# A change to a kernel

A Trainium2 kernel in raw Bass. Each change is traced through the code before it is run; then its result is given, and at the end why.

## The inputs

From the reference program:

~~~python
kernel_name = 'mk_flamingo_gated_d1_seqx_r2_54b98f'
~~~

The reference program's inputs, by name, type and shape:

~~~text
x: float32 [32, 256, 512]
ctx_1024: float32 [32, 256, 512]
g_xattn: float32 [1]
g_ffn: float32 [1]
L0_xattn_Wq: float32 [512, 512]
L0_xattn_bq: float32 [512]
L0_xattn_Wk: float32 [512, 512]
L0_xattn_bk: float32 [512]
L0_xattn_Wv: float32 [512, 512]
L0_xattn_bv: float32 [512]
L0_xattn_Wo: float32 [512, 512]
L0_xattn_bo: float32 [512]
L0_ffn_clip_x: float32 [1]
L0_ffn_clip_down: float32 [1]
L0_ffn_w_gate: float32 [1408, 512]
L0_ffn_w_up: float32 [1408, 512]
L0_ffn_w_down: float32 [512, 1408]
~~~

## The kernel

This version passes the check below. Parts that the changes do not touch are left out, as marked.

~~~python
from contextlib import ExitStack
import concourse.bass as bass
from concourse import mybir
F32 = mybir.dt.float32
F16 = mybir.dt.float16
I32 = mybir.dt.int32
BF16 = mybir.dt.bfloat16
ALU = mybir.AluOpType
ACT = mybir.ActivationFunctionType
AX_X = mybir.AxisListType.X
RMAX = bass.bass_isa.ReduceOp.max
P = 128
WS = 16.0
# ... lines 14 to 19 left out
def gated_block_kernel(nc, x, ctx, g_xattn, g_ffn, Wq, bq, Wk, bk, Wv, bv, Wo, bo,
                       clip_x, clip_down, w_gate, w_up, w_down, out):
    B, S, D = x.shape
    I = w_gate.shape[0]
    H = 16
    DK = D // H
    G = 2 * S
    NG = B * S // G
    NT = G // P
    KC = D // P
    HPC = P // DK
    IC = I // P
# ... lines 32 to 34 left out
    assert G == 512 and KC == 4 and NT == 4 and I % P == 0 and KH == 2
    SC = WS * WS
# ... lines 37 to 42 left out
    with es:
        sem_names = {}
        def sem(name):
            return es.enter_context(nc.semaphore(name))
        def alloc(stack, name, shape, dt):
            return stack.enter_context(nc.sbuf_tensor(name, shape, dt))
        id32 = alloc(es, "id32", [P, P], F32)
        id16 = alloc(es, "id16", [P, P], F16)
        idb = alloc(es, "idb", [P, P], BF16)
        ones32 = alloc(es, "ones32", [P, P], F32)
        shift2 = alloc(es, "shift2", [P, NG * NT], F32)
        rstd2 = alloc(es, "rstd2", [P, NG * NT], F32)
        amax2 = alloc(es, "amax2", [P, NG * NT], F32)
        small = alloc(es, "small", [P, 64], F32)
# ... lines 57 to 63 stand in the diff
        xh = alloc(p1, "xh", [P, NT, D], F16)
        xl = alloc(p1, "xl", [P, NT, D], F16)
        ch = alloc(p1, "ch", [P, NT, D], F16)
        cl = alloc(p1, "cl", [P, NT, D], F16)
        xT = alloc(p1, "xT", [P, KC, 2, G], F16)
        cT = alloc(p1, "cT", [P, KC, 2, G], F16)
        wT = [alloc(p1, f"w{n}T", [P, KC, 2, D], F16) for n in "qkvo"]
        parts = alloc(p1, "parts", [P, KC, 4, G], F16)
        stacks = alloc(p1, "stacks", [P, 2, H, G], F16)
        qst, kst = stacks[:, 0, :, :], stacks[:, 1, :, :]
        v = alloc(p1, "v", [P, NT, D], F32)
        pr = alloc(p1, "pr", [P, 4, 2, KH, S], F32)
        o32 = alloc(p1, "o32", [P, 2, S], F32)
        rs = alloc(p1, "rs", [P, 2, S], F32)
        oh = alloc(p1, "oh", [P, KC, G], F16)
        ol = alloc(p1, "ol", [P, KC, G], F16)
# ... lines 80 to 87 stand in the diff
        bst2 = alloc(p1, "bst2", [P, NT, 6], F32)
        mv2 = alloc(p1, "mv2", [P, NT, 2], F32)
        r2 = alloc(p1, "r2", [P, NT], F32)
        am2 = alloc(p1, "am2", [P, NT], F32)
        ve = alloc(p1, "ve", [P, 2, NT], F32)
        rt = alloc(p1, "rt", [P, 2, NT], F32)
        nw = alloc(p1, "nw", [P, 2, 3, NT], F32)
        mx = alloc(p1, "mx", [P, H, 2, KH], F32)
        mT = alloc(p1, "mT", [H * 2 * KH, P], F16)
        onesP = alloc(p1, "onesP", [P, DK], F32)
        p1.close()
# ... lines 99 to 104 left out
        csb = alloc(p2, "csb", [P, D], F32)
        wgT = alloc(p2, "wgT", [P, KC, I], BF16)
        wuT = alloc(p2, "wuT", [P, KC, I], BF16)
        wdT = alloc(p2, "wdT", [P, IC, D], BF16)
        diag = alloc(p2, "diag", [P, KC, P], F32)
        amaxh = alloc(p2, "amaxh", [P, NG * IC], F32)
        x2 = alloc(p2, "x2", [P, 2, NT, D], F32)
        xq = alloc(p2, "xq", [P, NT, D], BF16)
        hres = alloc(p2, "hres", [P, 2, IC * G], F32)
        xqT = alloc(p2, "xqT", [P, 2, KC, G], BF16)
# ... lines 115 to 117 left out
        pbs = [es.enter_context(nc.psum_tensor(f"bank{n}", [P, 512], F32)) for n in range(4, 8)]
        spair = [es.enter_context(nc.psum_tensor(f"spair{n}", [P, 2, 512], F32)) for n in range(2)]
        obank = pbs[0]
        pj = pbs[1:4]
# ... lines 122 to 125 left out
        bias_in = sem("bias_in")
        tanh_done = sem("tanh_done")
        const_done = sem("const_done")
# ... lines 129 to 154 left out
        stacked = [sem(f"stacked{c}") for c in range(KC)]
# ... lines 156 to 167 left out
        v_mm = sem("v_mm")
        v_ready = sem("v_ready")
        o_mm = sem("o_mm")
        res_in = sem("res_in")
        res_bias = sem("res_bias")
        x1_ready = sem("x1_ready")
        x1_stored = sem("x1_stored")
        x1_stats = sem("x1_stats")
        x1_mv = sem("x1_mv")
# ... lines 177 to 182 stand in the diff
        fw_inv = sem("fw_inv")
        fw_round = sem("fw_round")
        fw_top = sem("fw_top")
        fw_int = sem("fw_int")
        fw_turned = sem("fw_turned")
        gate_up_ready = sem("gate_up_ready")
        down_ready = sem("down_ready")
        diag_ready = sem("diag_ready")
# ... lines 191 to 222 left out
        def wait(eng, sem, value, alone=False):
            if isinstance(value, int):
                if value > 0:
                    eng.wait_ge(sem, value)
                return
            eng.wait_ge(sem, value)
            if alone:
                eng.sem_inc(waits_passed, 1)
        block = es.enter_context(nc.Block())
        pr_flat = pr[:, :, :, :, :].rearrange("p a b c q -> p (a b c q)")
        pr_parts = pr_flat[:, NT * D:2 * NT * D].bitcast(F16)
        w_buf = (xres[:, :, :], ndev[:, :, :], v[:, :, :], pr_flat[:, 0:NT * D].rearrange("p (t d) -> p t d", t=NT))
        w_hb = (oh[:, :, :], pr_parts[:, 0:NT * D].rearrange("p (t d) -> p t d", t=NT))
        w_lb = (ol[:, :, :], pr_parts[:, NT * D:2 * NT * D].rearrange("p (t d) -> p t d", t=NT))
# ... lines 237 to 239 left out
        ffn_src = [b.rearrange("p (t d) -> p t d", t=nt) for b, nt in ((hb[:, 0, :], IC), (hb[:, 1, :], IC), (hres[:, 0, :], KC))]
        y = yh[:, 0:2 * NT * D].rearrange("p (a t d) -> p a t d", a=2, t=NT)
        y_bf = yh[:, :].bitcast(BF16)
        ffn_int = [b.rearrange("p (t d) -> p t d", t=nt) for b, nt in ((w_ints[:, 0, :], IC), (w_ints[:, 1, :], IC), (y_bf[:, 0:IC * G], KC))]
        ffn_tiles = (IC, IC, KC)
# ... lines 245 to 256 left out
        @block.sync
        def _(sp):
            for m in range(2):
                sp.dma_start(w_buf[m], w_nat[m]).then_inc(w_in[m], 16)
            sp.dma_start(xbuf[:, :, :], xg[0]).then_inc(x_in, 16)
            sp.dma_start(small[:, GX:GX + 1], g_xattn.partition_broadcast(P)).then_inc(small_in, 16)
            sp.dma_start(small[:, GF:GF + 1], g_ffn.partition_broadcast(P)).then_inc(small_in, 16)
            sp.dma_start(small[:, CX:CX + 1], clip_x.partition_broadcast(P)).then_inc(small_in, 16)
# ... lines 265 to 271 stand in the diff
            sp.dma_start(w_buf[3], w_nat[3]).then_inc(w_in[3], 16)
            def load_x(n):
                wait(sp, x_hi, n, alone=True)
                wait(sp, x_lo, n, alone=True)
                sp.dma_start(xbuf[:, :, :], xg[n]).then_inc(x_in, 16)
            def load_c(n):
                wait(sp, c_hi, n, alone=True)
                wait(sp, c_lo, n, alone=True)
                sp.dma_start(cbuf[:, :, :], cg[n]).then_inc(c_in, 16)
            def stack(i, j, c):
                wait(sp, qk_hi, i * 8 + 2 * c + 2, alone=True)
                wait(sp, qk_lo, i * 8 + 2 * c + 2, alone=True)
                if j is not None:
# ... lines 285 to 294 left out
            def load_res(j):
                wait(sp, x1_stored, j * 16, alone=True)
                wait(sp, x1_dev, j * NT, alone=True)
                sp.dma_start(xres[:, :, :], xg[j]).then_inc(res_in, 16)
            def store_x1(j):
                wait(sp, x1_ready, j * NT + NT, alone=True)
                sp.dma_start(og[j], xres[:, :, :]).then_inc(x1_stored, 16)
            load_x(1)
            load_c(1)
            for c in range(KC):
# ... lines 305 to 312 left out
            def body(i, j, nxt):
                for c in range(KC):
                    stack(i, j, c)
                if nxt is not None:
                    load_c(nxt)
                    load_x(nxt)
                store_x1(j)
                mrow(i)
                load_res(j + 1)
            with sp.Fori(1, NG - 2) as i:
                body(i, i - 1, i + 2)
            body(NG - 2, NG - 3, None)
            body(NG - 1, NG - 2, None)
            wait(sp, v_mm, NG * NT)
# ... lines 327 to 344 left out
            with sp.Fori(0, NS // 2) as i:
# ... lines 346 to 370 left out
            with sp.Fori(0, (NS - 4) // 2) as i:
# ... lines 372 to 383 left out
        def _(pool):
# ... lines 385 to 396 left out
            def low_parts(n):
                wait(pool, c_hi, n + 1)
                wait(pool, turned, n * 8)
                pool.tensor_tensor(cl[:, :, :], cbuf[:, :, :], ch[:, :, :], ALU.subtract).then_inc(c_lo, 1)
                wait(pool, x_hi, n + 1)
                pool.tensor_tensor(xl[:, :, :], xbuf[:, :, :], xh[:, :, :], ALU.subtract).then_inc(x_lo, 1)
            def root(n, which):
                dst, done = ((rstd, x_rstd), (r2, x1_rstd))[which]
# ... lines 405 to 408 left out
                for step in range(NEWTON):
                    pool.tensor_tensor(a[0], r0, r0, ALU.mult).then_inc(newton[which], 1)
                    wait(pool, newton[which], k + 4 * step + 1)
                    pool.tensor_tensor(a[1], a[0], ve[:, which, :], ALU.mult).then_inc(newton[which], 1)
                    wait(pool, newton[which], k + 4 * step + 2, alone=True)
                    pool.tensor_scalar(a[2], a[1], -0.5, 1.5, ALU.mult, ALU.add).then_inc(newton[which], 1)
                    wait(pool, newton[which], k + 4 * step + 3)
                    if step < NEWTON - 1:
                        pool.tensor_tensor(r0, r0, a[2], ALU.mult).then_inc(newton[which], 1)
                        wait(pool, newton[which], k + 4 * step + 4)
                    else:
                        pool.tensor_tensor(dst[:, :], r0, a[2], ALU.mult).then_inc(done, 1)
            def x_rstds(n):
                root(n, 0)
            def o_low(j, g):
                c, b = g // 2, g % 2
                wait(pool, norm_done, j * NGR + g + 1)
                wait(pool, o_hi, j * NGR + g + 1)
# ... lines 427 to 436 stand in the diff
            low_parts(0)
# ... lines 438 to 447 stand in the diff
                if nxt is not None:
                    low_parts(nxt)
                x1_rstds(j)
            with pool.Fori(1, NG - 1) as i:
                body(i - 1, i + 1)
            body(NG - 2, None)
            body(NG - 1, None)
            pool.wait_ge(m1_part, 1)
            pool.partition_all_reduce(small[:, M1A:M1A + 1], small[:, M1:M1 + 1], P, RMAX).then_inc(m1_all, 1)
            pool.wait_ge(m2_part, 1)
            pool.partition_all_reduce(small[:, M2A:M2A + 1], small[:, M2:M2 + 1], P, RMAX).then_inc(m2_all, 1)
            def add_res(n, r, par):
                wait(pool, r_in[par], r * 16 + 16)
                for t in range(NT):
                    wait(pool, y_scaled, n * NT + t + 1)
                    pool.tensor_tensor(y[:, par, t, :], y[:, par, t, :], x2[:, par, t, :], ALU.add).then_inc(y_ready, 1)
            with pool.Fori(0, NG // 2) as i:
# ... lines 465 to 467 left out
        def _(act):
            def constants():
                act.wait_ge(small_in, 64)
                act.activation(small[:, TGX:TGX + 1], small[:, GX:GX + 1], ACT.Tanh).then_inc(tanh_done, 1)
                act.activation(small[:, TGF:TGF + 1], small[:, GF:GF + 1], ACT.Tanh).then_inc(tanh_done, 1)
                act.activation(small[:, EX:EX + 1], small[:, CX:CX + 1], ACT.Exp, scale=-1.0).then_inc(sig_exp, 1)
                act.activation(small[:, ED:ED + 1], small[:, CD:CD + 1], ACT.Exp, scale=-1.0).then_inc(sig_exp, 1)
            def high_parts(n):
                wait(act, c_in, n * 16 + 16)
                wait(act, turned, n * 8)
                act.activation(ch[:, :, :], cbuf[:, :, :], ACT.Copy).then_inc(c_hi, 1)
                wait(act, x_norm, n * NT + NT)
                act.activation(xh[:, :, :], xbuf[:, :, :], ACT.Copy).then_inc(x_hi, 1)
            def qk_high(i, g):
                c, w = g // 2, g % 2
                wait(act, qk_mm, i * 8 + g + 1)
# ... lines 484 to 489 stand in the diff
                act.activation(pr[:, u % 4, :, :, :].rearrange("p a b q -> p (a b q)"),
                               spair[u % 2][:, :, :].rearrange("p a q -> p (a q)"), ACT.Exp,
                               scale=1.0 / (SC * float(DK) ** 0.5)).then_inc(exp_done, 1)
            def o_high(j, g):
                c, b = g // 2, g % 2
                wait(act, norm_done, j * NGR + g + 1)
                wait(act, v_mm, j * NT + NT)
                act.activation(oh[:, c, b * S:b * S + S], o32[:, g % 2, :], ACT.Copy).then_inc(o_hi, 1)
            def turn_copies(n, ks):
                for k in ks:
                    wait(act, turned, n * 8 + k + 1)
                    dst = xT if k < 4 else cT
                    act.activation(dst[:, k % 4, :, :].rearrange("p a e -> p (a e)"),
                                   pj[(1 + k) % 3][:, :].bitcast(F16), ACT.Copy).then_inc(xT_odd, 1)
            def mT_copy(i):
                wait(act, mT_mm, i + 1)
                wait(act, mrow_in, i * 16)
                act.activation(mT[:, :], obank[0:H * 2 * KH, 0:P], ACT.Copy, scale=-1.0 / SC).then_inc(mT_ready, 1)
            for m in range(4):
                act.wait_ge(w_in[m], 16)
                wait(act, w_turned, 4 * m - 4)
                act.activation(w_hb[m % 2], w_buf[m], ACT.Copy, scale=WS).then_inc(w_hi, 1)
                if m == 1:
# ... lines 513 to 527 stand in the diff
                exps(j, 1)
                if i is not None:
                    qk_high(i, 1)
                for g in range(NGR - 1):
                    exps(j, 2 * g + 2)
                    exps(j, 2 * g + 3)
                    if i is not None and g + 2 < 8:
# ... lines 535 to 542 stand in the diff
                if i is not None:
# ... lines 544 to 553 stand in the diff
                    act.activation(ffn_src[m][:, t, :], ffn_src[m][:, t, :], ACT.Identity,
                                   scale=winv[:, m, t:t + 1], bias=small[:, S1:S1 + 1]).then_inc(fw_round, 1)
            def weight_copies(m):
                for t in range(IC):
                    u = m * IC + t
                    act.wait_ge(fw_turned, u + 1)
                    act.activation((wgT, wuT)[m][:, :, t * P:t * P + P],
                                   pj[u % 3][:, 0:256].bitcast(BF16).rearrange("p (k q) -> p k q", k=KC),
                                   ACT.Copy).then_inc(gate_up_ready, 1)
            weight_round(0)
            weight_round(1)
            weight_copies(0)
            weight_round(2)
            weight_copies(1)
            def silu(n, par, t):
                k = par * IC + t
                wait(act, gu_mm, n * 2 * IC + 2 * t + 1)
                wait(act, h_done, n * IC + t - 1)
                act.activation(sil[:, k % 2, :], spair[k % 2][:, 0, :], ACT.Silu,
                               scale=gsc[:, 0, t:t + 1]).then_inc(silu_done, 1)
            def x_round(n, r, par, t):
                if t == 0:
                    wait(act, f_in[par], r * 16 + 16)
                at = bass.ds(n * NT + t, 1)
                act.activation(x2[:, par, t, :], x2[:, par, t, :], ACT.Identity, scale=rstd2[:, at],
                               bias=shift2[:, at]).then_inc(f_norm, 1)
                wait(act, f_norm, n * NT + t + 1)
                act.activation(x2[:, par, t, :], x2[:, par, t, :], ACT.Identity, scale=small[:, INVX:INVX + 1],
                               bias=small[:, S1:S1 + 1]).then_inc(f_round, 1)
            def f_copies(n, par):
                for s in range(2):
                    wait(act, f_turned, n * 2 + s + 1)
                    act.activation(xqT[:, par, 2 * s:2 * s + 2, :].rearrange("p a e -> p (a e)"),
                                   (pj[0], pj[1])[s][:, :].bitcast(BF16), ACT.Copy).then_inc(f_ready, 1)
            def group(n, par, nxt):
                for t in range(IC):
                    silu(n, par, t)
                    if t < NT and nxt is not None:
                        x_round(*nxt, t)
                    if t == 7 and nxt is not None:
                        f_copies(nxt[0], nxt[2])
# ... lines 595 to 601 left out
            with act.Fori(1, NS // 2) as i:
# ... lines 603 to 607 left out
            def h_round(m, par):
                act.activation(h_read(m, par), h_read(m, par), ACT.Identity, scale=small[:, INVH:INVH + 1],
                               bias=small[:, S1:S1 + 1]).then_inc(hr_done, 1)
            for k, (a, b) in enumerate(PIECES):
                part = h_read(0, 0)[:, a * G:b * G]
                act.activation(part, part, ACT.Identity, scale=small[:, INVH:INVH + 1],
                               bias=small[:, S1:S1 + 1]).then_inc(hr_done if b == IC else hr_first, 1)
            for m in range(1, KEPT):
                h_round(m, m % 2)
            with act.Fori(0, NS // 2) as i:
# ... lines 618 to 620 left out
        @block.vector
        def _(dve):
            dve.memset(onesP[:, :], 1.0 / WS).then_inc(ones_ready, 1)
            dve.memset(ones32[:, :], 1.0).then_inc(ones_ready, 1)
            dve.memset(small[:, S1:S1 + 1], MAGIC).then_inc(ones_ready, 1)
            def constants():
                dve.wait_ge(tanh_done, 2)
                dve.wait_ge(bias_in, 64)
# ... lines 629 to 639 stand in the diff
                dve.wait_ge(w_hi, m + 1)
                wait(dve, w_turned, 4 * m - 4)
                dve.scalar_tensor_tensor(out=w_lb[m % 2], in0=w_buf[m], scalar=WS,
                                         in1=w_hb[m % 2], op0=ALU.mult, op1=ALU.subtract).then_inc(w_lo, 1)
                for k in range(KC):
                    u = 4 * m + k
                    dve.wait_ge(w_turned, u + 1)
                    dve.tensor_copy(wT[m][:, k, :, :].rearrange("p a e -> p (a e)"),
                                    pj[u % 3][:, :].bitcast(F16)).then_inc(w_ready, 1)
            def guess(n, which):
                src, moments = ((mv, x_mv), (mv2, x1_mv))[which]
                wait(dve, moments, n * NT + NT)
                dve.tensor_scalar(ve[:, which, :], src[:, :, 1], EPS, None, ALU.add).then_inc(var_eps[which], 1)
                wait(dve, var_eps[which], n + 1)
                dve.tensor_scalar(rt[:, which, :].bitcast(I32), ve[:, which, :].bitcast(I32), -0.5, RSQRT_BITS,
                                  ALU.mult, ALU.add).then_inc(guessed[which], 1)
# ... lines 656 to 667 left out
            def x_norm_tile(n, t):
# ... lines 669 to 671 left out
                dve.tensor_scalar(xbuf[:, t, :], xbuf[:, t, :], mv[:, t, 0:1], rstd[:, t:t + 1],
                                  ALU.subtract, ALU.mult).then_inc(x_norm, 1)
            def x_prep_norm(n):
                for t in range(NT):
                    x_norm_tile(n, t)
            def turn_copy(n, k, dst, bank):
                wait(dve, turned, n * 8 + k + 1)
                dve.tensor_copy(dst[:, k % 4, :, :].rearrange("p a e -> p (a e)"),
                                pj[bank][:, :].bitcast(F16)).then_inc(xT_even, 1)
            def qk_low(i, g):
                c, w = g // 2, g % 2
# ... lines 683 to 692 stand in the diff
                    wait(dve, o_hi, j * NGR + g - 1)
                    wait(dve, o_lo, j * NGR + g - 1)
                dve.reciprocal(rs[:, g % 2, :], obank[:, S:2 * S]).then_inc(recip_done, 1)
                wait(dve, recip_done, j * NGR + g + 1)
                dve.tensor_tensor(o32[:, g % 2, :], obank[:, 0:S], rs[:, g % 2, :], ALU.mult).then_inc(norm_done, 1)
            def key_max(i, u):
                c, b, half = u // 4, (u // 2) % 2, u % 2
                h = HPC * c + 2 * half
# ... lines 701 to 706 stand in the diff
                dve.scalar_tensor_tensor(out=xres[:, t, :], in0=pj[(t) % 3][:, :],
                                         scalar=small[:, TGX256:TGX256 + 1], in1=xres[:, t, :],
                                         op0=ALU.mult, op1=ALU.add).then_inc(x1_ready, 1)
            def x1_tile_stats(j, t):
                wait(dve, x1_ready, j * NT + t + 1)
                dve.bn_stats(bst2[:, t, :], xres[:, t, :]).then_inc(x1_stats, 1)
            def x1_measure(j):
                for t in range(NT):
                    wait(dve, x1_stats, j * NT + t + 1, alone=True)
                    dve.bn_aggr(mv2[:, t, :], bst2[:, t, :]).then_inc(x1_mv, 1)
                guess(j, 1)
# ... lines 718 to 733 stand in the diff
                dve.tensor_scalar(wsc[:, m, 0:nt], wsc[:, m, 0:nt], 1.0 / QMAX, None, ALU.mult).then_inc(fw_scale, 1)
                dve.wait_ge(fw_scale, m + 1)
                dve.reciprocal(winv[:, m, 0:nt], wsc[:, m, 0:nt]).then_inc(fw_inv, 1)
            def weight_int(m):
                dve.wait_ge(fw_round, sum(ffn_tiles[:m + 1]))
                dve.tensor_scalar(ffn_int[m], ffn_src[m], MAGIC, QMAX, ALU.subtract, ALU.min).then_inc(fw_top, 1)
                dve.wait_ge(fw_top, m + 1)
                dve.tensor_scalar(ffn_int[m], ffn_int[m], -QMAX - 1.0, None, ALU.max).then_inc(fw_int, 1)
            def prep_turns(n, first):
                for k in range(0, 8, 2):
                    turn_copy(n, k, xT if k < 4 else cT, (first + k) % 3)
            weight_parts(0)
            x_prep_stats(0)
            weight_parts(1)
            x_prep_norm(0)
# ... lines 749 to 754 stand in the diff
                if g >= 2:
                    key_max(0, 2 * g - 4)
                    key_max(0, 2 * g - 3)
# ... lines 758 to 771 stand in the diff
                for g in range(NGR - 1):
# ... lines 773 to 778 stand in the diff
                        if g == NT - 1:
                            x_moments(nxt)
                    if i is None and g >= 2:
                        for k in range(5 * (g - 2), min(5 * (g - 1), 2 * IC)):
                            m, t = k // IC, k % IC
                            wait(dve, fw_in[m], 16)
                            dve.tensor_reduce(wsc[:, m, t:t + 1], ffn_src[m][:, t, :], AX_X, ALU.max,
                                              apply_absolute_value=True).then_inc(fw_max, 1)
                if i is not None:
                    key_max(i, 0)
                    key_max(i, 1)
                norm(j, NGR - 1)
                if i is None:
                    weight_scale(0, IC)
# ... lines 793 to 799 stand in the diff
                        key_max(i, 3 + 2 * t)
                for t in range(NT):
                    if t == 2 and i is None:
                        weight_int(0)
                    if t == 3:
                        x1_tile_stats(j, 0)
                        x1_tile_stats(j, 1)
                    x1_tile(j, t)
                    if i is not None and t < 3:
                        key_max(i, 10 + 2 * t)
                        key_max(i, 11 + 2 * t)
                if nxt is not None:
                    prep_turns(nxt, 1)
                x1_tile_stats(j, 2)
                x1_tile_stats(j, 3)
                x1_measure(j)
                if i is None:
                    dve.wait_ge(fw_in[2], 16)
                    dve.tensor_reduce(wsc[:, 2, 0:KC], ffn_src[2], AX_X, ALU.max,
                                      apply_absolute_value=True).then_inc(fw_max, 1)
# ... lines 820 to 837 stand in the diff
            dve.wait_ge(sc_step, 1)
            dve.reciprocal(small[:, INVX:INVX + 1], small[:, SX:SX + 1]).then_inc(sc_step, 1)
            dve.wait_ge(fw_scale, 3)
            dve.tensor_scalar(gsc[:, :, :], wsc[:, 0:2, :], small[:, SX:SX + 1], None, ALU.mult).then_inc(sc_step, 1)
            weight_int(2)
            down_copies()
            for c in range(KC):
                dve.tensor_scalar(diag[:, c, :], id32[:, :], wsc[:, 2, c:c + 1], None, ALU.mult).then_inc(diag_ready, 1)
            dve.wait_ge(sc_step, 3)
            dve.wait_ge(diag_mm, 1)
            dve.tensor_copy(csb[:, :], obank[:, :]).then_inc(colsc_ready, 1)
            def f_limit(n, par, half):
# ... lines 850 to 853 left out
                dve.tensor_scalar(xq[:, part, :], x2[:, par, part, :], MAGIC, QMAX, ALU.subtract,
# ... lines 855 to 858 left out
            def h_tile(n, par, t):
# ... lines 860 to 862 left out
                dve.scalar_tensor_tensor(out=h_place(n, par)[:, t * G:t * G + G], in0=spair[k % 2][:, 1, :],
                                         scalar=gsc[:, 1, t:t + 1], in1=sil[:, k % 2, :],
                                         op0=ALU.mult, op1=ALU.mult).then_inc(h_done, 1)
            def h_measure(n, par, t):
                wait(dve, h_done, n * IC + t + 1)
                dve.tensor_reduce(amaxh[:, bass.ds(n * IC + t, 1)], h_place(n, par)[:, t * G:t * G + G], AX_X,
                                  ALU.max, apply_absolute_value=True).then_inc(h_max, 1)
            def group(n, par, r, nxt):
                wait(dve, h_out[par], r * 16)
                for t in range(IC):
# ... lines 873 to 875 left out
                    if nxt is not None:
                        if t in (2, 4):
                            f_limit(*nxt, t // 2 - 1)
                        if t == 5:
                            f_floor(nxt[0])
# ... lines 881 to 886 left out
            with dve.Fori(1, NS // 2) as i:
# ... lines 888 to 892 left out
            dve.tensor_reduce(small[:, M2:M2 + 1], amaxh[:, :], AX_X, ALU.max).then_inc(m2_part, 1)
            dve.wait_ge(m2_all, 1)
            dve.tensor_scalar(small[:, SH:SH + 1], small[:, M2A:M2A + 1], small[:, SIGD:SIGD + 1], 1.0 / QMAX,
                              ALU.mult, ALU.mult).then_inc(sc_step, 1)
            dve.wait_ge(sc_step, 4)
            dve.reciprocal(small[:, INVH:INVH + 1], small[:, SH:SH + 1]).then_inc(sc_step, 1)
            dve.wait_ge(colsc_ready, 1)
            dve.tensor_scalar(csb[:, :], csb[:, :], small[:, SH:SH + 1], small[:, TGF:TGF + 1],
                              ALU.mult, ALU.mult).then_inc(sc_step, 1)
            def h_quant(n, r, par):
                wait(dve, hr_done, n + 1)
                wait(dve, d_mm, (n - 1) * NT)
                dve.tensor_scalar(hq[par], h_read(n, par), MAGIC, QMAX, ALU.subtract, ALU.min).then_inc(ht_done, 1)
                wait(dve, ht_done, n + 1)
                dve.tensor_scalar(hq[par], hq[par], -QMAX - 1.0, None, ALU.max).then_inc(hq_ready, 1)
            def y_tile(n, r, par, t):
                wait(dve, d_mm, n * NT + t + 1)
                wait(dve, y_out[par], r * 16)
                dve.tensor_tensor(y[:, par, t, :], pbs[t][:, :], csb[:, :], ALU.mult).then_inc(y_scaled, 1)
# ... lines 912 to 915 left out
            for k, (a, b) in enumerate(PIECES):
# ... lines 917 to 919 left out
                dve.tensor_scalar(part, h_read(0, 0)[:, a * G:b * G], MAGIC, QMAX, ALU.subtract,
# ... lines 921 to 927 left out
            with dve.Fori(KEPT // 2, NG // 2 - 1) as i:
# ... lines 929 to 936 left out
        def _(pe):
# ... lines 938 to 940 left out
            for m in range(4):
                pe.wait_ge(w_hi, m + 1)
                pe.wait_ge(w_lo, m + 1)
                for k in range(KC):
                    u = 4 * m + k
                    wait(pe, w_ready, u - 2)
                    dst = pj[u % 3][:, :].bitcast(F16)
                    for s, src in enumerate((w_hb[m % 2], w_lb[m % 2])):
                        for t in range(NT):
                            last = pe.transpose(dst[:, s * D + t * P:s * D + t * P + P],
# ... lines 951 to 953 left out
            def turn(n, k, bank):
# ... lines 955 to 962 left out
                dst = pj[bank][:, :].bitcast(F16)
# ... lines 964 to 968 left out
            def three(dst, pairs):
                n = len(pairs)
                for k, (a, b) in enumerate(pairs):
                    pe.matmul(dst, a[0], b[0], start=(k == 0), stop=False)
                    pe.matmul(dst, a[0], b[1], start=False, stop=False)
                    last = pe.matmul(dst, a[1], b[0], start=False, stop=(k == n - 1))
                return last
            def qk(i, g):
# ... lines 977 to 983 left out
                three(pj[g % 3][:, :],
                      [([wT[w][:, k, s, c * P:c * P + P] for s in range(2)], [src[:, k, s, :] for s in range(2)])
                       for k in range(KC)]).then_inc(qk_mm, 1)
            def vproj(i, t):
                if t < 3:
                    wait(pe, qk_lo, i * 8 + 6 + t)
                else:
                    wait(pe, v_ready, i * NT + 1)
                three(pj[(2 + t) % 3][:, :],
                      [([cT[:, k, s, t * P:t * P + P] for s in range(2)], [wT[2][:, k, s, :] for s in range(2)])
                       for k in range(KC)]).then_inc(v_mm, 1)
            def oproj(j, t, i):
# ... lines 996 to 998 left out
                if t < 3 and i is not None:
                    wait(pe, v_ready, i * NT + 2 + t)
# ... lines 1001 to 1004 left out
                three(pj[t % 3][:, :],
                      [([w_[:, k, t * P:t * P + P] for w_ in (oh, ol)], [wT[3][:, k, s, :] for s in range(2)])
                       for k in range(KC)]).then_inc(o_mm, 1)
# ... lines 1008 to 1023 left out
            def turn_max(i):
                wait(pe, max_done, i * NU + NU, alone=True)
                wait(pe, norm_done, i * NGR, alone=True)
                pe.transpose(obank[0:H * 2 * KH, 0:P], mx[:, :, :, :].rearrange("p h b q -> p (h b q)"),
# ... lines 1028 to 1045 left out
            def pv(j, g):
                c, b = g // 2, g % 2
                wait(pe, exp_done, j * NU + 2 * g + 2, alone=True)
                if g == 0:
                    wait(pe, v_ready, j * NT + NT, alone=True)
# ... lines 1051 to 1053 left out
                for ones in (False, True):
                    for kh in range(KH):
                        for a in range(HPC):
                            h = HPC * c + a
                            at = S if ones else 0
                            last = pe.matmul(obank[DK * a:DK * a + DK, at:at + S],
# ... lines 1060 to 1067 left out
                    else:
                        wait(pe, (xT_even, xT_odd)[(k - 3) % 2], n * 4 + (k - 3) // 2 + 1)
                    turn(n, k, (1 + k) % 3)
            turns(0, range(8), (w_ready, 14))
            for g in range(8):
                qk(0, g)
                if g >= 2:
                    max_pair(0, g - 2)
            for t in range(NT):
# ... lines 1077 to 1083 stand in the diff
                if i is not None:
                    qk(i, 0)
                score(j, 0)
                score(j, 1)
                if i is not None:
                    qk(i, 1)
                for g in range(NGR - 1):
                    score(j, 2 * g + 2)
                    pv(j, g)
                    score(j, 2 * g + 3)
                    if i is not None and g + 2 < 8:
                        qk(i, g + 2)
                if i is not None:
                    max_pair(i, 0)
                pv(j, NGR - 1)
                for t in range(NT):
                    if i is not None:
                        vproj(i, t)
                        max_pair(i, 1 + t)
                for t in range(NT):
                    oproj(j, t, i)
                    if i is not None and t < 3:
                        max_pair(i, 5 + t)
                if nxt is not None:
                    turns(nxt, range(TM), (x1_ready, j * NT + 2))
                if i is not None:
                    turn_max(i)
                if nxt is not None:
                    turns(nxt, range(TM, 8), (x1_ready, j * NT + 2))
            with pe.Fori(1, NG - 1) as i:
                body(i, i - 1, i + 1)
            body(NG - 1, NG - 2, None)
            body(None, NG - 1, None)
            pe.wait_ge(x1_ready, NG * NT)
            for m in range(3):
                src = ffn_int[m]
                pe.wait_ge(fw_int, m + 1)
                for t in range(IC):
# ... lines 1122 to 1126 left out
                    dst = pj[u % 3][:, 0:256].bitcast(BF16)
                    for k in range(KC):
# ... lines 1129 to 1131 left out
            pe.wait_ge(diag_ready, KC)
            for c in range(KC):
                last = pe.matmul(obank[:, c * P:c * P + P], ones32[:, :], diag[:, c, :], start=True, stop=True)
            last.then_inc(diag_mm, 1)
            pe.wait_ge(down_ready, IC)
            def f_turn(n):
                wait(pe, f_int, n + 1)
                wait(pe, f_ready, n * 2)
                for s in range(2):
                    dst = pj[s][:, :].bitcast(BF16)
# ... lines 1142 to 1146 left out
            def gate_up(n, par, t):
# ... lines 1148 to 1151 left out
                for s, w in enumerate((wgT, wuT)):
                    if s == 1:
                        wait(pe, h_done, n * IC + t - 1)
                    for kc in range(KC):
                        last = pe.matmul(spair[k % 2][:, s, :], w[:, kc, t * P:t * P + P], xqT[:, par, kc, :],
                                         start=(kc == 0), stop=(kc == KC - 1))
                    last.then_inc(gu_mm, 1)
            def group(n, par, nxt):
                for t in range(IC):
                    gate_up(n, par, t)
                    if t == 7 and nxt is not None:
                        f_turn(nxt)
# ... lines 1164 to 1166 left out
            with pe.Fori(1, NS // 2) as i:
# ... lines 1168 to 1188 left out
            with pe.Fori(1, NG // 2) as i:
# ... lines 1190 to 1210 left out
~~~

## The check

Each version is built for the chip and then run in the instruction-level simulator with its race detector on. The run must end, and the outputs must be finite and agree with the reference within bounds. A version can fail by a data race, a semaphore race, a deadlock, NaN or inf, wrong values, a read of memory that it has not written, or a refusal by the build. The simulator fills memory that was never written with NaN and refuses most reads of bytes that still belong to an earlier tile.

## Change 1, to the kernel above

~~~diff
--- before.py
+++ after.py
@@ -57,7 +57,7 @@
         def col(k):
             return small[:, k:k + 1]
         (GX, GF, CX, CD, TGX, TGX256, TGF, M1, M1A, SIGX, SIGD, SX, INVX, M2, M2A, SH, INVH,
-         CDN, EX, ED, EX1, ED1, S1, S2) = range(24)
+         CDN, EX, ED, EX1, ED1, S1, S2, TGX16) = range(25)
         p1 = ExitStack()
         xbuf = alloc(p1, "xbuf", [P, NT, D], F32)
         cbuf = alloc(p1, "cbuf", [P, NT, D], F32)
@@ -80,8 +80,8 @@
         xres = alloc(p1, "xres", [P, NT, D], F32)
         ndev = alloc(p1, "ndev", [P, NT, D], F32)
         tgbo = alloc(p1, "tgbo", [P, D], F32)
-        bvb = alloc(p1, "bvb", [P, D], F32)
-        bqk = alloc(p1, "bqk", [P, 2, KC], F32)
+        bvr = alloc(p1, "bvr", [P, 2, KC, P], F16)
+        bqk = alloc(p1, "bqk", [P, 3, KC], F32)
         bst = alloc(p1, "bst", [P, NT, 6], F32)
         mv = alloc(p1, "mv", [P, NT, 2], F32)
         rstd = alloc(p1, "rstd", [P, NT], F32)
@@ -177,6 +177,11 @@
         x1_rstd = sem("x1_rstd")
         x1_dev = sem("x1_dev")
         x1_max = sem("x1_max")
+        x1_shift = sem("x1_shift")
+        bv_hi = sem("bv_hi")
+        bv_lo = sem("bv_lo")
+        bo_mm = sem("bo_mm")
+        bo_ready = sem("bo_ready")
         fw_in = [sem(f"fw_in{m}") for m in range(3)]
         fw_max = sem("fw_max")
         fw_scale = sem("fw_scale")
@@ -265,7 +270,7 @@
             sp.dma_start(small[:, CD:CD + 1], clip_down.partition_broadcast(P)).then_inc(small_in, 16)
             sp.dma_start(bqk[:, 0, :], bq.rearrange("(c p) -> p c", p=P), allow_slow_non_contiguous=True).then_inc(bias_in, 16)
             sp.dma_start(bqk[:, 1, :], bk.rearrange("(c p) -> p c", p=P), allow_slow_non_contiguous=True).then_inc(bias_in, 16)
-            sp.dma_start(bvb[:, :], bv.partition_broadcast(P)).then_inc(bias_in, 16)
+            sp.dma_start(bqk[:, 2, :], bv.rearrange("(c p) -> p c", p=P), allow_slow_non_contiguous=True).then_inc(bias_in, 16)
             sp.dma_start(tgbo[:, :], bo.partition_broadcast(P)).then_inc(bias_in, 16)
             sp.dma_start(w_buf[2], w_nat[2]).then_inc(w_in[2], 16)
             sp.dma_start(cbuf[:, :, :], cg[0]).then_inc(c_in, 16)
@@ -427,10 +432,9 @@
                 wait(pool, v_mm, j * NT + NT)
                 pool.tensor_tensor(ol[:, c, b * S:b * S + S], o32[:, g % 2, :], oh[:, c, b * S:b * S + S],
                                    ALU.subtract).then_inc(o_lo, 1)
-            def residual(j):
+            def residual(j, t):
                 wait(pool, res_in, j * 16 + 16)
-                for t in range(NT):
-                    pool.tensor_tensor(xres[:, t, :], xres[:, t, :], tgbo[:, :], ALU.add).then_inc(res_bias, 1)
+                pool.tensor_tensor(xres[:, t, :], xres[:, t, :], tgbo[:, :], ALU.add).then_inc(res_bias, 1)
             def x1_rstds(j):
                 root(j, 1)
             x_rstds(0)
@@ -438,10 +442,11 @@
             pool.wait_ge(x_lo, 1)
             x_rstds(1)
             low_parts(1)
-            pool.wait_ge(const_done, 5)
+            pool.wait_ge(bo_ready, 1)
             def body(j, nxt):
-                residual(j)
                 for g in range(NGR):
+                    if g >= NT:
+                        residual(j, g - NT)
                     o_low(j, g)
                     if g == 3 and nxt is not None:
                         x_rstds(nxt)
@@ -484,6 +489,14 @@
                 wait(act, stacked[c], i * STK)
                 act.activation(parts[:, c, 2 * w, :], pj[g % 3][:, :], ACT.Identity,
                                bias=bqk[:, w, c:c + 1]).then_inc(qk_hi, 1)
+            def v_copy(i, t):
+                wait(act, v_mm, i * NT + t + 1)
+                act.activation(v[:, t, :], pj[(2 + t) % 3][:, :], ACT.Copy, scale=1.0 / WS).then_inc(v_ready, 1)
+            def spread(j, t):
+                wait(act, x1_shift, 2 * j + 2)
+                wait(act, x1_max, j * NT)
+                at = bass.ds(j * NT + t, 1)
+                act.activation(ndev[:, t, :], xres[:, t, :], ACT.Abs, scale=rstd2[:, at], bias=shift2[:, at]).then_inc(x1_dev, 1)
             def exps(j, u):
                 wait(act, s_mm, j * NU + u + 1)
                 wait(act, pv_mm, j * NGR + u // 2 - 1 + 2)
@@ -513,15 +526,17 @@
                     constants()
                 if m == 2:
                     high_parts(0)
-            act.wait_ge(const_done, 5)
+            act.wait_ge(const_done, 6)
             turn_copies(0, range(1, 8, 2))
             for g in range(8):
                 qk_high(0, g)
+            for t in range(NT):
+                v_copy(0, t)
             high_parts(1)
             turn_copies(1, range(1, TM, 2))
             mT_copy(0)
             turn_copies(1, range(TM | 1, 8, 2))
-            def body(i, j, nxt):
+            def body(i, j, before, nxt):
                 if i is not None:
                     qk_high(i, 0)
                 exps(j, 0)
@@ -535,8 +550,13 @@
                         qk_high(i, g + 2)
                     if g > 0:
                         o_high(j, g - 1)
+                    if g < NT and before is not None:
+                        spread(before, g)
                 o_high(j, NGR - 2)
                 o_high(j, NGR - 1)
+                if i is not None:
+                    for t in range(NT):
+                        v_copy(i, t)
                 if nxt is not None:
                     high_parts(nxt)
                     turn_copies(nxt, range(1, TM, 2))
@@ -544,10 +564,13 @@
                     mT_copy(i)
                 if nxt is not None:
                     turn_copies(nxt, range(TM | 1, 8, 2))
-            with act.Fori(1, NG - 1) as i:
-                body(i, i - 1, i + 1)
-            body(NG - 1, NG - 2, None)
-            body(None, NG - 1, None)
+            body(1, 0, None, 2)
+            with act.Fori(2, NG - 1) as i:
+                body(i, i - 1, i - 2, i + 1)
+            body(NG - 1, NG - 2, NG - 3, None)
+            body(None, NG - 1, NG - 2, None)
+            for t in range(NT):
+                spread(NG - 1, t)
             def weight_round(m):
                 act.wait_ge(fw_inv, m + 1)
                 for t in range(ffn_tiles[m]):
@@ -629,11 +652,12 @@
                 dve.tensor_scalar(small[:, TGX256:TGX256 + 1], small[:, TGX:TGX + 1], 1.0 / SC, None,
                                   ALU.mult).then_inc(const_done, 1)
                 dve.tensor_scalar(tgbo[:, :], tgbo[:, :], small[:, TGX:TGX + 1], None, ALU.mult).then_inc(const_done, 1)
-                dve.tensor_scalar(bqk[:, :, :], bqk[:, :, :], WS, None, ALU.mult).then_inc(const_done, 1)
+                dve.tensor_scalar(bqk[:, 0:2, :], bqk[:, 0:2, :], WS, None, ALU.mult).then_inc(const_done, 1)
+                dve.tensor_scalar(small[:, TGX16:TGX16 + 1], small[:, TGX:TGX + 1], 1.0 / WS, None, ALU.mult).then_inc(const_done, 1)
                 dve.wait_ge(sig_exp, 2)
                 for a, b in ((EX, EX1), (ED, ED1)):
                     dve.tensor_scalar(small[:, b:b + 1], small[:, a:a + 1], 1.0, None, ALU.add).then_inc(const_done, 1)
-                dve.wait_ge(const_done, 5)
+                dve.wait_ge(const_done, 6)
                 for a, b in ((EX1, SIGX), (ED1, SIGD)):
                     dve.reciprocal(small[:, b:b + 1], small[:, a:a + 1]).then_inc(const_done, 1)
             def weight_parts(m):
@@ -683,10 +707,6 @@
                 wait(dve, qk_hi, i * 8 + g + 1)
                 dve.scalar_tensor_tensor(out=parts[:, c, 2 * w + 1, :], in0=pj[g % 3][:, :], scalar=bqk[:, w, c:c + 1],
                                          in1=parts[:, c, 2 * w, :], op0=ALU.add, op1=ALU.subtract).then_inc(qk_lo, 1)
-            def v_copy(i, t):
-                wait(dve, v_mm, i * NT + t + 1)
-                dve.scalar_tensor_tensor(out=v[:, t, :], in0=pj[(2 + t) % 3][:, :], scalar=1.0 / WS,
-                                         in1=bvb[:, :], op0=ALU.mult, op1=ALU.add).then_inc(v_ready, 1)
             def norm(j, g):
                 wait(dve, pv_mm, j * NGR + g + 1 + 2)
                 if g >= 2:
@@ -701,6 +721,17 @@
                 wait(dve, max_mm, i * NU + u + 1)
                 dve.tensor_reduce(mx[:, h:h + 2, b, :], spair[u % 2][:, :, :].rearrange("p a (q k) -> p a q k", q=KH),
                                   AX_X, ALU.max).then_inc(max_done, 1)
+            def value_bias():
+                for c in range(KC):
+                    dve.tensor_scalar(bvr[:, 0, c, :], ones32[:, :], bqk[:, 2, c:c + 1], None, ALU.mult).then_inc(bv_hi, 1)
+                for c in range(KC):
+                    wait(dve, bv_hi, c + 1)
+                    dve.scalar_tensor_tensor(out=bvr[:, 1, c, :], in0=ones32[:, :], scalar=bqk[:, 2, c:c + 1],
+                                             in1=bvr[:, 0, c, :], op0=ALU.mult, op1=ALU.subtract).then_inc(bv_lo, 1)
+            def output_bias():
+                wait(dve, bo_mm, 1)
+                dve.scalar_tensor_tensor(out=tgbo[:, :], in0=obank[:, :], scalar=small[:, TGX16:TGX16 + 1], in1=tgbo[:, :],
+                                         op0=ALU.mult, op1=ALU.add).then_inc(bo_ready, 1)
             def x1_tile(j, t):
                 wait(dve, o_mm, j * NT + t + 1)
                 wait(dve, res_bias, j * NT + t + 1)
@@ -718,16 +749,13 @@
             def x1_spread(j):
                 wait(dve, x1_rstd, j + 1)
                 wait(dve, x1_mv, j * NT + NT)
-                for t in range(NT):
-                    dve.tensor_scalar(ndev[:, t, :], xres[:, t, :], mv2[:, t, 0:1], r2[:, t:t + 1],
-                                      ALU.subtract, ALU.mult).then_inc(x1_dev, 1)
                 at = bass.ds(j * NT, NT)
                 dve.scalar_tensor_tensor(out=shift2[:, at], in0=mv2[:, :, 0], scalar=-1.0, in1=r2[:, :],
-                                         op0=ALU.mult, op1=ALU.mult)
-                dve.tensor_copy(rstd2[:, at], r2[:, :])
-                wait(dve, x1_dev, j * NT + NT)
-                dve.tensor_reduce(amax2[:, at], ndev[:, :, :], AX_X, ALU.max,
-                                  apply_absolute_value=True).then_inc(x1_max, 1)
+                                         op0=ALU.mult, op1=ALU.mult).then_inc(x1_shift, 1)
+                dve.tensor_copy(rstd2[:, at], r2[:, :]).then_inc(x1_shift, 1)
+            def x1_top(j, t):
+                wait(dve, x1_dev, j * NT + t + 1)
+                dve.tensor_reduce(amax2[:, bass.ds(j * NT + t, 1)], ndev[:, t, :], AX_X, ALU.max).then_inc(x1_max, 1)
             def weight_scale(m, maxima):
                 dve.wait_ge(fw_max, maxima)
                 nt = ffn_tiles[m]
@@ -749,6 +777,7 @@
             constants()
             weight_parts(2)
             weight_parts(3)
+            value_bias()
             prep_turns(0, 1)
             for g in range(8):
                 qk_low(0, g)
@@ -758,14 +787,12 @@
                 if 4 <= g:
                     x_tile_stats(1, g - 4)
             x_moments(1)
-            for t in range(NT):
-                v_copy(0, t)
-                if t < 2:
-                    key_max(0, 12 + 2 * t)
-                    key_max(0, 13 + 2 * t)
+            for u in range(12, 16):
+                key_max(0, u)
+            output_bias()
             x_prep_norm(1)
             prep_turns(1, 1)
-            def body(i, j, nxt):
+            def body(i, j, before, nxt):
                 if i is not None:
                     qk_low(i, 0)
                     qk_low(i, 1)
@@ -773,6 +800,8 @@
                     norm(j, g)
                     if i is not None and g + 2 < 8:
                         qk_low(i, g + 2)
+                    if 1 <= g <= NT and before is not None:
+                        x1_top(before, g - 1)
                     if nxt is not None:
                         if g < NT:
                             x_tile_stats(nxt, g)
@@ -793,7 +822,6 @@
                     weight_scale(1, 2 * IC)
                 for t in range(NT):
                     if i is not None:
-                        v_copy(i, t)
                         key_max(i, 2 + 2 * t)
                         if nxt is not None:
                             x_norm_tile(nxt, t)
@@ -820,18 +848,21 @@
                     weight_scale(2, 2 * IC + 1)
                     weight_int(1)
                 x1_spread(j)
-            with dve.Fori(1, NG - 1) as i:
-                body(i, i - 1, i + 1)
-            body(NG - 1, NG - 2, None)
-            body(None, NG - 1, None)
-            dve.wait_ge(x1_max, NG)
+            body(1, 0, None, 2)
+            with dve.Fori(2, NG - 1) as i:
+                body(i, i - 1, i - 2, i + 1)
+            body(NG - 1, NG - 2, NG - 3, None)
+            body(None, NG - 1, NG - 2, None)
+            for t in range(NT):
+                x1_top(NG - 1, t)
+            dve.wait_ge(x1_max, NG * NT)
             dve.tensor_reduce(small[:, M1:M1 + 1], amax2[:, :], AX_X, ALU.max).then_inc(m1_part, 1)
             def down_copies():
                 for t in range(IC):
                     u = 2 * IC + t
                     dve.wait_ge(fw_turned, u + 1)
                     dve.tensor_copy(wdT[:, t, :], pj[u % 3][:, 0:256].bitcast(BF16)).then_inc(down_ready, 1)
-            dve.wait_ge(const_done, 7)
+            dve.wait_ge(const_done, 8)
             dve.wait_ge(m1_all, 1)
             dve.tensor_scalar(small[:, SX:SX + 1], small[:, M1A:M1A + 1], small[:, SIGX:SIGX + 1], 1.0 / QMAX,
                               ALU.mult, ALU.mult).then_inc(sc_step, 1)
@@ -1077,7 +1108,11 @@
                 vproj(0, t)
                 if t < 2:
                     max_pair(0, 6 + t)
+            pe.wait_ge(bv_lo, KC)
+            three(obank[:, :], [([bvr[:, s, k, :] for s in range(2)], [wT[3][:, k, s, :] for s in range(2)])
+                                for k in range(KC)]).then_inc(bo_mm, 1)
             turns(1, range(8), (v_ready, 2))
+            pe.wait_ge(bo_ready, 1)
             turn_max(0)
             pe.wait_ge(stack_ready, 2)
             def body(i, j, nxt):
~~~

### Trace

1. The diff, in order.
   - `small` gains column `TGX16` (24 of 64).
   - `bvb` (2048 B) becomes `bvr` [P,2,KC,P] F16 (2048 B); `bqk` grows by 16 B.
   - New semaphores: `x1_shift`, `bv_hi`, `bv_lo`, `bo_mm`, `bo_ready`.
   - SP loads `bv` into `bqk[:, 2, :]`.
   - Pool: `residual(j, t)` moves into g = 4..7; the gate becomes `bo_ready`.
   - ACT takes over `v_copy` and the new `spread` (`ndev`, `x1_dev`); its loop is peeled to start at 2; `spread(NG - 1, t)` is added after the last body.
   - DVE: `const_done` counts shift by one; `value_bias`, `output_bias` and `x1_top` are added; `x1_spread` is shortened; `x1_max` now counts NG*NT.
   - PE: three-term product into `obank`, then a wait on `bo_ready`.

2. Constants. DVE increments `const_done` for TGX256, `tgbo`, `bqk`, TGX16, EX1 and ED1, which makes 6, then two reciprocals, which makes 8. The waits read 6 (DVE, ACT) and 8 (before SX). `bias_in` still gets four DMAs of 16, so `dve.wait_ge(bias_in, 64)` covers `bqk[:, 2, :]`. Counts agree.

3. Bias algebra. Is moving `bv` past the softmax exact? The probabilities are divided by their own sum, so `bv` adds to o unchanged, and the output gains Wo·bv. `wT[3]` holds Wo times WS, so `obank` holds WS·(Wo·bv). TGX16 = tanh/WS cancels it, and `tgbo` already holds tanh·bo. The index map "(c p) -> p c" matches the contraction chunk k of `wT[3]`. The values are right.

4. New operands. `value_bias` reads `ones32` (memset at the DVE's start) and `bqk`, and writes fp16 to SBUF; each low part waits `bv_hi` at c + 1. All inputs start at partition 0, so the two-SBUF-input warning of the Trainium skill's VectorE page does not apply. `output_bias` has one PSUM tensor input and one SBUF input, which the PSUM page allows. The matmul output is [128, 512] fp32, one bank, begun with start=True. Legal.

5. Does the `obank` product collide with `turn_max(0)`? PE waits `bo_ready` >= 1 before `turn_max(0)`, and `bo_ready` comes from the DVE read. The prologue order also advances: DVE reaches `output_bias` after `key_max(0, 15)`, whose `max_pair(0, 7)` PE issues before the product; `vproj(0, 3)` needs `v_ready` >= 1 from ACT's `v_copy(0, 0)`, which needs only `v_mm`. No cycle there.

6. `v` and its PSUM banks. In the loop, ACT's `v_copy(i, t)` follows `o_high(j, NGR - 1)`, which waits `norm_done` for all of j, so every `pv(j, g)` has read `v`. Consumer counts (`v_ready` i*NT+1, i*NT+2+t, j*NT+NT) are unchanged. Turning group 1 after `vproj(0, 3)` needs `xh`, and ACT writes that in `high_parts(1)`, after its `v_copy(0, *)`. The waits inside `turn` are left out, so that ordering is not checked further.

7. Steady state, SP and ACT. SP ends a trip with `load_res(j + 1)`, waiting `x1_dev` >= (j+1)*4. For j = 0 that is 4, from `spread(0, 0..3)`, which ACT runs in body(2, 1, 0, ...) at g = 0..3. Those need `x1_shift` >= 2, from the end of DVE's body(1, 0, ...); `exps(1, 0..9)`, fed by stacks and `mrow` that SP issued before this wait; `qk_high(2, 0..5)`, fed by PE's `qk(2, 0..5)` and the same stacks; and `o_high(1, 0..2)`, fed by norms 0..2. Pool's `o_low(1, 0..3)` now precedes `residual(1, 0)`, so norms 2 to 5 get their `o_lo`. Nothing needs `res_in` before g = 4. The loop advances.

8. Steady state, DVE. `x1_top(before, g - 1)` at g = 1..4 waits for a spread that ACT issues at g = 0..3. At g = 4, `norm(j, 4)` needs `o_high(j, 2)`, and `x1_top(before, 3)` needs `spread(before, 3)`, both in ACT's g = 3. Reuse of `ndev` is held by `wait(act, x1_max, j * NT)`. The peeled trips name before = None, 0, ..., NG-3, NG-2, so groups 0 to NG-2 are all covered.

9. The tail, group NG-1. ACT's order after body(None, NG-1, NG-2, None) is `for t in range(NT): spread(NG - 1, t)`, then `weight_round(0)`, `weight_round(1)`, and so on. `spread(NG - 1, 0)` waits `x1_shift` >= 2*(NG-1)+2 = 2*NG. The only increments of `x1_shift` are the two in DVE's `x1_spread(j)`. The 2*NG value needs `x1_spread(NG - 1)`, the last call of DVE's body(None, NG-1, NG-2, None).

10. What does DVE wait for before that call? In that body i is None, so at t = 2 of the `x1_tile` loop `if t == 2 and i is None: weight_int(0)` runs. Its first line is `dve.wait_ge(fw_round, sum(ffn_tiles[:m + 1]))`, which is `fw_round` >= IC for m = 0. The printed `fw_round` increments are the rounding activations inside ACT's `weight_round`; the first call is `weight_round(0)`, after the four spreads of step 9. A second such wait, `weight_int(1)`, also stands before `x1_spread(j)`.

11. Can either side slip past? ACT is a strict FIFO queue by the Trainium skill's TensorE page, and a wait in its stream holds the later activations. The `weight_round` lines can only add waits or operations at or after those calls. Before the change ACT went straight from its last body to `weight_round(0)`, while DVE itself did the spread; the old order had no such edge. Now:
    - ACT: spread(NG-1, 0) waits `x1_shift` = 2*NG, ahead of weight_round(0).
    - DVE: weight_int(0) waits `fw_round` = IC, ahead of x1_spread(NG-1).
    Even with DVE at t = 2, only x1_tile(NG-1, 0) and (NG-1, 1) are issued, so the moments of that group do not exist yet. The cycle closes.

12. Remaining places. `dve.wait_ge(x1_max, NG * NT)` matches NT increments per group. `bqk` itself grows by 16 B. Hidden SP lines 327 to 344 may wait on `x1_max` or `x1_dev`; they cannot supply `x1_shift` for a group whose moments are missing.

13. Weighing. The bias folding, counts and loop are sound on the printed lines. The cycle of steps 9 to 11 holds on every schedule: ACT and DVE stop in the last attention body, before any FFN weight is rounded. No earlier fault was found. The forecast is a deadlock.

Verdict before the run: it deadlocks (chance of passing: 3 in 100).

### Result

The version deadlocked.

~~~text
DeadlockException: Deadlock detected!
simulate(): machine quiescent with 20 timeline(s) still parked — deadlock:
  core 0 I-1733: parked on SemWait { wait: SyncWait { sync_type: semaphore, id: 167, ant_name: Some("x1_shift"), wait_mode: sem_ge_imm, wait_value: Some(32), wait_reg: None }, receive_overhead_ns: 4 }
  core 0 I-3469: parked on SemWait { wait: SyncWait { sync_type: semaphore, id: 178, ant_name: Some("fw_round"), wait_mode: sem_ge_imm, wait_value: Some(11), wait_reg: None }, receive_overhead_ns: 7 }
  core 0 I-430: parked on SemWait { wait: SyncWait { sync_type: semaphore, id: 160, ant_name: Some("x1_ready"), wait_mode: sem_ge_imm, wait_value: Some(64), wait_reg: None }, receive_overhead_ns: 0 }
  core 0 I-6721: parked on SemWait { wait: SyncWait { sync_type: semaphore, id: 160, ant_name: Some("x1_ready"), wait_mode: sem_ge_imm, wait_value: Some(64), wait_reg: None }, receive_overhead_ns: 12 }
  core 0 I-973: parked on SemWait { wait: SyncWait { sync_type: semaphore, id: 125, ant_name: Some("x1_rstd_guessed"), wait_mode: sem_ge_imm, wait_value: Some(16), wait_reg: None }, receive_overhead_ns: 35 }
[cut]
~~~

## Trying a fix

Steps 9 to 11 found it. The parked `x1_shift` wait for 32 is `spread(NG - 1, 0)`; the `fw_round` wait for 11 is `weight_int(0)`. A repair must put both rounds that DVE needs before `x1_spread(NG - 1)` ahead of ACT's tail spreads. The printed message is cut.

~~~diff
--- before.py
+++ after.py
@@ -570,6 +570,4 @@
             body(NG - 1, NG - 2, NG - 3, None)
             body(None, NG - 1, NG - 2, None)
-            for t in range(NT):
-                spread(NG - 1, t)
             def weight_round(m):
                 act.wait_ge(fw_inv, m + 1)
@@ -586,4 +584,6 @@
             weight_round(0)
             weight_round(1)
+            for t in range(NT):
+                spread(NG - 1, t)
             weight_copies(0)
             weight_round(2)
~~~

`weight_int(0)` and `weight_int(1)` now get their `fw_round` counts, so DVE reaches `x1_spread(NG - 1)` and releases the spreads. The two rounds wait only for `fw_inv`, which DVE gives earlier. Before the change the last spread also followed both rounds, so `xres` and `ndev` should still be intact. No space or count changes. The remaining risk is a left-out SP wait with an old `x1_max` count, or a fault in the FFN part that the deadlock hid. Chance of passing: 85 in 100.

The patched version passed the check.

The run confirms that the tail advances and that the left-out SP waits cause no fault in the simulator; the patched version was not run on a chip. The patch cures the cycle and keeps all of the change. The "must" of the try is too strict: moving both `weight_int` calls behind `x1_spread` would break the printed cycle too, untested.

## Why change 1 failed

A wait must not stand ahead of the producer that its own release needs. That follows from the code, with the strict FIFO of ACT and DVE in the Trainium skill's TensorE page. Before the change DVE did the spread itself and ACT went straight to its rounds, so `weight_int(0)` inside the body was harmless. A chip would hang too: the skill's debugging page names unsatisfiable waits as a cause.

The trace in hindsight. The cause and the forecast of the trace were right, and steps 9 to 11 decided it. Step 13 is false in "ACT and DVE stop in the last attention body": only DVE does; ACT has left its last body and is parked in the first spread after it, as step 9 says. The patched version keeps the bias folding, operands and steady-state loop, so its pass settles steps 2 to 8 for the simulator. Step 6 left the waits in `turn` unchecked, and step 12 left the hidden SP lines open. No second fault showed.

To carry over. When work moves from one in-order engine to another, list what each queue issues around it in the peeled last trip too: a wait placed ahead of an older producer can close a cycle that the steady loop does not have.
